# A change to a kernel

A Trainium2 kernel in raw Bass. Each change is traced through the code before it is run; then its result is given, and at the end why.

## The inputs

From the reference program:

~~~python
kernel_name = 'mk_xattn_seq_d1_seqx_r4_c0a098'
~~~

The reference program's inputs, by name, type and shape:

~~~text
x: float32 [2, 1024, 256]
ctx_768: float32 [2, 154, 192]
L0_xattn_ln1_g: float32 [256]
L0_xattn_ln1_b: float32 [256]
L0_xattn_ln2_g: float32 [256]
L0_xattn_ln2_b: float32 [256]
L0_xattn_ln3_g: float32 [256]
L0_xattn_ln3_b: float32 [256]
L0_xattn_sa_wq: float32 [256, 1024]
L0_xattn_sa_wk: float32 [256, 1024]
L0_xattn_sa_wv: float32 [256, 1024]
L0_xattn_sa_wo: float32 [1024, 256]
L0_xattn_sa_bo: float32 [256]
L0_xattn_ca_wq: float32 [256, 1024]
L0_xattn_ca_wk: float32 [192, 1024]
L0_xattn_ca_wv: float32 [192, 1024]
L0_xattn_ca_wo: float32 [1024, 256]
L0_xattn_ca_bo: float32 [256]
L0_xattn_ff_w1: float32 [256, 2048]
L0_xattn_ff_b1: float32 [2048]
L0_xattn_ff_w2: float32 [1024, 256]
L0_xattn_ff_b2: float32 [256]
~~~

## The kernel

This version passes the check below. Parts that the changes do not touch are left out, as marked.

~~~python
from contextlib import ExitStack
import concourse.bass as bass
from concourse import mybir
F32 = mybir.dt.float32
F32R = mybir.dt.float32r
ALU = mybir.AluOpType
ACT = mybir.ActivationFunctionType
AX = mybir.AxisListType
BATCH, SEQ, DM = 2, 1024, 256
DC, TC = 192, 154
HEADS, DH = 16, 64
DA = HEADS * DH
DFF = 1024
ROWS = BATCH * SEQ
P = 128
KD = DM // P
KC, PC = 2, DC // 2
HALF = 512
NBLK = ROWS // HALF
PAIRS = HEADS // 2
NPAIR = BATCH * PAIRS
EPS = 1e-5
SCALE = DH ** -0.5
class Plan:
    def __init__(self, own):
        self.own = own
        self.keys = SEQ if own else TC
        self.ks = P if own else TC // 2
        self.kt = self.keys // self.ks
        self.units = 2 * self.kt
        self.kin = KD if own else KC
        self.pin = P if own else PC
        self.kcols = [(c, min(HALF, self.keys - c)) for c in range(0, self.keys, HALF)]
        self.khalf = len(self.kcols)
        self.prep = (["K"] * self.khalf + ["Q"] * 2 + ["V"] * self.khalf + ["T"] * self.khalf + ["M"] * 2)
        self.nprep = len(self.prep)
        self.nsplit = self.khalf + 2
        self.at = {"K": 0, "Q": self.khalf, "V": self.khalf + 2, "T": 2 * self.khalf + 2, "M": 3 * self.khalf + 2}
        self.tiles = 16 * self.khalf if own else 8
        self.steps = self.order_own() if own else self.order_context()
    def order_own(self):
        nxt = {0: [("K", 0)], 1: [("K", 1)], 2: [("Q", 0)], 3: [("Q", 1)], 6: [("V", 0)], 7: [("V", 1)],
               8: [("T", 0)], 9: [("T", 1)], 12: [("M", 0)]}
        n = 0
        for u in range(5, 15):
            upto = (16 * (u - 4) + 4) // 5
            nxt.setdefault(u, [])
            nxt[u] += [("X", t) for t in range(n, upto)]
            n = upto
            if u == 9:
                nxt[u].append(("C", 0))
            if u == 14:
                nxt[u].append(("C", 1))
        out = []
        for u in range(self.units):
            if u == 0:
                out += [("M", "cur", 1), ("O", "cur", 0)]
            out.append(("S", "cur", u))
            out.append(("P", "prev", self.units - 1) if u == 0 else ("P", "cur", u - 1))
            out += {2: [("D", "prev", 1)], 4: [("Y", "prev", (1, 0))], 5: [("Y", "prev", (1, 1))],
                    10: [("D", "cur", 0)], 12: [("Y", "cur", (0, 0))], 13: [("Y", "cur", (0, 1))]}.get(u, [])
            out += [(kind, "next", a) for kind, a in nxt.get(u, [])]
            if u == 8:
                out.append(("W", "after", 0))
        return out
    def order_context(self):
        X = lambda a, b: [("X", "next", t) for t in range(a, b)]
        return [("M", "cur", 1), ("O", "cur", 0), ("S", "cur", 0), ("P", "prev", 3), ("K", "next", 0), ("Q", "next", 0),
                ("S", "cur", 1), ("P", "cur", 0), ("D", "prev", 1), ("Q", "next", 1), ("V", "next", 0), ("Y", "prev", (1, 0)),
                ("W", "after", 0),
                ("S", "cur", 2), ("P", "cur", 1), ("Y", "prev", (1, 1)), ("T", "next", 0)] + X(0, 4) + [("C", "next", 0),
                ("S", "cur", 3), ("D", "cur", 0), ("P", "cur", 2)] + X(4, 8) + [("C", "next", 1),
                ("Y", "cur", (0, 0)), ("M", "next", 0), ("Y", "cur", (0, 1))]
    def order(self, j, have):
        of = {"prev": j - 1, "cur": j, "next": j + 1, "after": j + 2}
        par = {"prev": 1, "cur": 0, "next": 1, "after": 0}
        return [(kind, of[w], a, par[w]) for kind, w, a in self.steps if w in have]
    def added(self, u):
        return (u // self.kt) * (self.kt - 1) + max(u % self.kt, 1)
SELF, CROSS = Plan(True), Plan(False)
def after(eng, sem, value):
    if not isinstance(value, int) or value > 0:
        eng.wait_ge(sem, value)
def fixed(eng, value):
    return value if isinstance(value, int) else eng.snap(value)
def bodies(eng, plan, emit):
    emit(plan.order(-1, ("next",)), 1, first=True)
    emit(plan.order(0, ("cur", "next", "after")), 0)
    with eng.Fori(1, NPAIR - 2, 2) as j:
        emit(plan.order(j, ("prev", "cur", "next", "after")), 1)
        emit(plan.order(j + 1, ("prev", "cur", "next", "after")), 0)
    emit(plan.order(NPAIR - 1, ("prev", "cur")), 1)
    emit(plan.order(NPAIR, ("prev",)), 0)
def block_kernel(nc, io, out):
    with ExitStack() as ctx:
        sem_names = {}
        def sem(name):
            sem_names[name] = ctx.enter_context(nc.semaphore(name))
            return sem_names[name]
        def sb(name, shape, dt=F32, of=ctx):
            return of.enter_context(nc.sbuf_tensor(name, shape, dt))
        xT = sb("xT", [P, KD, ROWS])
        h_hi = sb("h_hi", [P, KD, ROWS], F32R)
        h_lo = sb("h_lo", [P, KD, ROWS], F32R)
        ident = sb("ident", [P, P])
        ones = sb("ones", [P, DH])
        mean_w = sb("mean_w", [P, P])
        eps = sb("eps", [P, 1])
        NORM_V, FF_V = 3 * KD, 2 * DFF // P
        vecs = sb("vecs", [P, 3 * NORM_V + FF_V])
        vec_rows = sb("vec_rows", [3 * NORM_V + FF_V, P])
        ln_g = lambda L, k: vecs[:, L * NORM_V + k:L * NORM_V + k + 1]
        ln_b = lambda L, k: vecs[:, L * NORM_V + KD + k:L * NORM_V + KD + k + 1]
        out_b = lambda L, k: vecs[:, L * NORM_V + 2 * KD + k:L * NORM_V + 2 * KD + k + 1]
        ff_b1 = lambda f: vecs[:, 3 * NORM_V + f:3 * NORM_V + f + 1]
        psum = ctx.enter_context(nc.psum_tensor("psum", [P, 8, HALF], F32))
        attn = ExitStack()
# ... lines 118 to 124 left out
        wo_lo = [sb(f"wo_lo{b}", [P, DM], F32R, attn) for b in range(2)]
        kk = [sb(f"kk{b}", [P, 2, SEQ], F32R, attn) for b in range(2)]
        kl = [sb(f"kl{b}", [P, 2, SEQ], F32R, attn) for b in range(2)]
        qq = [sb(f"qq{b}", [P, 2, SEQ], F32R, attn) for b in range(2)]
        qm = [sb(f"qm{b}", [P, 2, SEQ], F32R, attn) for b in range(2)]
        val = [sb(f"val{b}", [P, SELF.kt, P], F32, attn) for b in range(2)]
        m_part = sb("m_part", [P, 2, 2, 4, 2], F32, attn)
        m_cols = [sb(f"m_cols{b}", [P, P], F32, attn) for b in range(2)]
# ... lines 133 to 136 left out
        valT = sb("valT", [P, 2, HALF], F32, late)
        probs = [sb(f"probs{b}", [P, 2, HALF], F32, late) for b in range(4)]
        acc = [sb(f"acc{b}", [P, 2, HALF], F32, late) for b in range(2)]
        recip = sb("recip", [P, HALF], F32, late)
# ... lines 141 to 145 left out
        x_in = sb("x_in", [P, ROWS // P, DM], F32, norm)
        c_in = sb("c_in", [CROSS.ks, BATCH * CROSS.kt, DC], F32, norm)
        cen = [sb(f"cen{b}", [P, KD, HALF], F32, norm) for b in range(2)]
        sq = [sb(f"sq{b}", [P, KD, HALF], F32, norm) for b in range(2)]
# ... lines 150 to 156 left out
        KF = DFF // P
# ... lines 158 to 191 left out
        def names(pre):
            return {n: sem(f"{pre}_{n}") for n in (
                "w_loaded", "w_hi", "w_lo", "wo_loaded", "wo_hi", "wo_lo", "prep_ready", "prep_free", "split_hi",
                "moved", "x_ready", "x_read", "m_cols", "m_moved0", "m_moved1", "s_ready", "exp_done", "pv_done", "acc_done",
                "fold_ready", "fold_free", "norm_done", "o_hi", "o_lo")}
        sems = {SELF: names("self"), CROSS: names("cross")}
# ... lines 198 to 211 left out
        W = {SELF: (io["sa_wq"], io["sa_wk"], io["sa_wv"], io["sa_wo"]),
             CROSS: (io["ca_wq"], io["ca_wk"], io["ca_wv"], io["ca_wo"])}
        SRC = {SELF: (h_hi, h_lo), CROSS: (c_hi, c_lo)}
        SC, PV, MX, PREP, FOLD = 0, 2, 4, 6, 7
        def cols(start, n):
            return bass.ds(start, n)
        block = ctx.enter_context(nc.Block())
        @block.sync
        def _(sp):
            for n in range(NBLK):
                t = HALF // P
                sp.dma_start(x_in[:, n * t:(n + 1) * t, :],
                             io["x"].rearrange("b (t p) d -> p (b t) d", p=P)[:, n * t:(n + 1) * t, :]).then_inc(s_x[n], 16)
            sp.dma_start(c_in[:], io["ctx"].rearrange("b (t p) d -> p (b t) d", p=CROSS.ks)).then_inc(s_ctx, 16)
            for i, (g, b, nb) in enumerate((("ln1_g", "ln1_b", "sa_bo"), ("ln2_g", "ln2_b", "ca_bo"), ("ln3_g", "ln3_b", "ff_b2"))):
                for v, name in enumerate((g, b, nb)):
# ... lines 228 to 230 left out
            def attention(plan, h_count):
                S = sems[plan]
                wq, wk, wv, wo = W[plan]
                def load_w(J):
                    p0 = fixed(sp, (J % PAIRS) * P)
                    after(sp, S["w_lo"], J)
                    for i, w in enumerate((wq, wk, wv)):
                        n, kin = (P, KD) if i == 0 else (plan.pin, plan.kin)
                        sp.dma_start(w_raw[0:n, i, 0:kin, :],
                                     w.rearrange("(k p) c -> p k c", p=n)[:, :, cols(p0, P)]).then_inc(S["w_loaded"], 16)
                def emit(steps, par, first=False):
                    if first:
                        if plan is SELF:
                            load_w(0)
# ... lines 245 to 248 left out
                    for kind, J, a, dp in steps:
                        b = par ^ dp
                        g = plan.nprep * J + plan.at.get(kind, 0)
                        if kind == "W":
                            load_w(J)
# ... lines 254 to 257 left out
                        elif kind in ("K", "Q"):
                            split = fixed(sp, g + a + 1)
                            if kind == "K" and a == 0:
                                after(sp, S["s_ready"], 2 * plan.units * (J - 1))
                            sp.wait_ge(S["prep_free"], split)
                            s = a if kind == "K" else 2 + a
                            c0, n = plan.kcols[a] if kind == "K" else (a * HALF, HALF)
                            both, single, lo = (kk[b], kl[b], None) if kind == "K" else (qq[b], qm[b], 1)
                            own, other = slice(0, DH), slice(DH, P)
                            for h in range(2):
# ... lines 268 to 274 left out
                        elif kind == "M":
                            sp.wait_ge(S["prep_free"], g + a + 1)
                            for h in range(2):
                                row = DH if h == 0 else 0
                                sp.dma_start(qm[b][row:row + 1, h, a * HALF:(a + 1) * HALF].rearrange("o (t c) -> o t c", t=4).bitcast(F32),
                                             m_rows[a][4 * h:4 * h + 4, :].bitcast(F32)).then_inc(S[f"m_moved{a}"], 16)
                bodies(sp, plan, emit)
# ... lines 282 to 295 left out
        def _(pe):
            def bank(n, width=HALF):
                return psum[:, n, 0:width]
            pe.wait_ge(s_const, 1)
            for n in range(NBLK):
# ... lines 301 to 310 left out
            for k in range(KC):
                for t in range(BATCH * CROSS.kt):
                    mm = pe.transpose(psum[0:PC, 6 + k, t * CROSS.ks:(t + 1) * CROSS.ks],
                                      c_in[:, t, k * PC:(k + 1) * PC], ident[0:CROSS.ks, 0:CROSS.ks])
                mm.then_inc(s_ct_ready, 1)
            def normalise(L):
# ... lines 317 to 319 left out
                else:
                    S = sems[SELF if L == 1 else CROSS]
# ... lines 322 to 333 left out
            def attention(plan, h_count):
                S = sems[plan]
                src_hi, src_lo = SRC[plan]
                def project(which, src, kin, pin, c0, n):
                    hi, lo = src
                    for k in range(kin):
                        a_hi, a_lo = w_hi[0:pin, which, k, :], w_lo[0:pin, which, k, :]
                        x_hi, x_lo = hi[0:pin, k, cols(c0, n)], lo[0:pin, k, cols(c0, n)]
                        for m, (w, x) in enumerate(((a_hi, x_hi), (a_hi, x_lo), (a_lo, x_hi))):
                            mm = pe.matmul(bank(PREP, n), w, x, start=(k == 0 and m == 0), stop=(k == kin - 1 and m == 2))
                    return mm
                def emit(steps, par, first=False):
                    if first:
                        pe.wait_ge(s_h, h_count)
                        pe.wait_ge(s_const_v, 3)
                        if plan is CROSS:
                            pe.wait_ge(s_ct, KC)
                    for kind, J, a, dp in steps:
                        b = par ^ dp
                        g = plan.nprep * J + plan.at.get(kind, 0)
                        if kind in "KQV":
                            if kind == "K" and a == 0:
                                pe.wait_ge(S["w_lo"], J + 1)
                            after(pe, S["prep_free"], g + a)
                            if kind == "Q":
                                mm = project(0, (h_hi, h_lo), KD, P, (J // PAIRS) * SEQ + a * HALF, HALF)
                            else:
                                c0, n = plan.kcols[a]
                                mm = project(1 if kind == "K" else 2, (src_hi, src_lo), plan.kin, plan.pin,
                                             (J // PAIRS) * plan.keys + c0, n)
                            mm.then_inc(S["prep_ready"], 1)
                        elif kind == "T":
                            pe.wait_ge(S["prep_free"], g + a)
                            n = plan.kt // plan.khalf
                            for t in range(n):
                                mm = pe.transpose(psum[0:plan.ks, PREP, t * P:(t + 1) * P],
                                                  valT[:, a, t * plan.ks:(t + 1) * plan.ks], ident[:])
                            mm.then_inc(S["prep_ready"], 1)
                        elif kind == "X":
                            n = plan.tiles * J + a
                            if a == 0:
                                pe.wait_ge(S["moved"], 96 * plan.nsplit * (J + 1))
                            after(pe, S["x_read"], n - 1)
                            if plan.khalf == 2:
                                half, h, t, kh = a // 16, a // 2 % 2, a // 4 % 4, a % 2
                                q0 = half * HALF + t * P
                                mm = pe.matmul(bank(MX + a % 2), qq[b][:, h, q0:q0 + P], kk[b][:, h, kh * HALF:(kh + 1) * HALF],
                                               start=True, stop=True)
                            else:
                                for h in range(2):
                                    mm = pe.matmul(psum[:, MX + a % 2, h * plan.keys:(h + 1) * plan.keys],
                                                   qq[b][:, h, a * P:(a + 1) * P], kk[b][:, h, 0:plan.keys], start=True, stop=True)
                            mm.then_inc(S["x_ready"], 1)
                        elif kind == "M":
                            pe.wait_ge(S["m_cols"], 2 * J + a + 1)
                            pe.wait_ge(S["prep_free"], g + a)
                            pe.transpose(psum[:, PREP, 0:P], m_cols[a][:], ident[:]).then_inc(S["prep_ready"], 1)
                        elif kind == "S":
                            half, kt = a // plan.kt, a % plan.kt
                            if kt == 0:
                                pe.wait_ge(S[f"m_moved{half}"], 32 * (J + 1))
                            ks = slice(kt * plan.ks, (kt + 1) * plan.ks)
                            qs = slice(half * HALF, (half + 1) * HALF)
                            for h in range(2):
                                after(pe, S["exp_done"], 2 * plan.units * J + 2 * a + h - 1)
                                pe.matmul(psum[0:plan.ks, SC + h, :], kk[b][:, h, ks], qq[b][:, h, qs], start=True, stop=False)
                                pe.matmul(psum[0:plan.ks, SC + h, :], kl[b][:, h, ks], qm[b][:, h, qs],
                                          start=False, stop=True).then_inc(S["s_ready"], 1)
                        elif kind == "P":
                            half, kt = a // plan.kt, a % plan.kt
                            if kt == 0:
                                after(pe, S["norm_done"], 2 * J + half - 1)
                            pe.wait_ge(S["exp_done"], 2 * plan.units * J + 2 * a + 2)
                            for h in range(2):
                                d = slice(h * DH, (h + 1) * DH)
                                mm = pe.matmul(psum[d, PV + half, :], val[b][0:plan.ks, kt, d], probs[a % 4][0:plan.ks, h, :],
                                               start=(kt == 0), stop=(kt == plan.kt - 1))
                            mm.then_inc(S["pv_done"], 1)
                        elif kind == "D":
                            pe.wait_ge(S["acc_done"], (plan.kt - 1) * (2 * J + a + 1))
                            after(pe, S["fold_free"], 6 * J + 3 * a)
                            for h in range(2):
                                mm = pe.matmul(psum[h * DH:(h + 1) * DH, FOLD, :], ones[0:plan.ks, :], acc[a][0:plan.ks, h, :],
                                               start=True, stop=True)
                            mm.then_inc(S["fold_ready"], 1)
                        elif kind == "Y":
                            half, m = a
                            if m == 0:
                                pe.wait_ge(S["o_lo"], 2 * J + half + 1)
                                pe.wait_ge(S["wo_lo"], J + 1)
                            pe.wait_ge(S["fold_free"], 6 * J + 3 * half + 1 + m)
                            mc = slice(m * P, (m + 1) * P)
                            pe.matmul(bank(FOLD), wo_hi[b][:, mc], o_hi[:], start=True, stop=False)
                            pe.matmul(bank(FOLD), wo_hi[b][:, mc], o_lo[:], start=False, stop=False)
                            pe.matmul(bank(FOLD), wo_lo[b][:, mc], o_hi[:], start=False, stop=True).then_inc(S["fold_ready"], 1)
                bodies(pe, plan, emit)
            def feed_forward():
                def turn(n):
                    pe.wait_ge(s_yT, n + 1)
                    after(pe, s_rows, 2 * n)
                    for t in range(4):
                        for m in range(KD):
                            mm = pe.transpose(psum[:, 6 + t // 2, (t % 2) * DM + m * P:(t % 2) * DM + (m + 1) * P],
                                              yT[:, m, t * P:(t + 1) * P], ident[:])
                        if t % 2:
                            mm.then_inc(s_turn, 1)
                def down(n, f):
                    q = KF * n + f
                    if f == 0:
                        after(pe, s_yT, n)
                    pe.wait_ge(s_hid_lo, q + 1)
                    for m in range(KD):
                        mc = slice(m * P, (m + 1) * P)
                        for i, (w, x) in enumerate(((w2_hi, hid_hi), (w2_hi, hid_lo), (w2_lo, hid_hi))):
                            mm = pe.matmul(bank(4 + m), w[:, f, mc], x[:, f % 2, :], start=(f == 0 and i == 0),
                                           stop=(f == KF - 1 and i == 2))
                    mm.then_inc(s_y, 1)
                def one(n, tail):
                    for f in range(KF):
                        q = KF * n + f
                        for c, bk, ready, read in ((DFF + f * P, 2 + f % 2, s_gate, s_gel), (f * P, f % 2, s_lin, s_hid)):
                            after(pe, read, q - 1)
                            for k in range(KD):
                                for i, (w, x) in enumerate(((w1_hi, h_hi), (w1_hi, h_lo), (w1_lo, h_hi))):
                                    mm = pe.matmul(bank(bk), w[:, k, c:c + P], x[:, k, cols(n * HALF, HALF)],
                                                   start=(k == 0 and i == 0), stop=(k == KD - 1 and i == 2))
                            mm.then_inc(ready, 1)
                        if f:
                            down(n, f - 1)
                        if f == 2 and tail:
                            turn(n - 1)
                    down(n, KF - 1)
                pe.wait_ge(s_w1_lo, 3)
                pe.wait_ge(s_h, 3 * NBLK)
                one(0, False)
                with pe.Fori(1, NBLK) as n:
                    one(n, True)
                turn(NBLK - 1)
            normalise(0)
# ... lines 473 to 478 left out
        def _(dve):
# ... lines 480 to 482 left out
            for b in range(2):
                dve.memset(m_cols[b][:], 0.0)
                dve.memset(qm[b][:].bitcast(F32), 0.0)
                dve.memset(kl[b][:].bitcast(F32), 0.0).then_inc(s_klz, 1)
                dve.wait_ge(s_klz, b + 1)
                dve.memset(kl[b][DH:DH + 1, 0, :].bitcast(F32), -1.0)
                dve.memset(kl[b][0:1, 1, :].bitcast(F32), -1.0).then_inc(s_const_v, 1)
            for n in range(NBLK):
                for k in range(KD):
# ... lines 492 to 529 left out
            def attention(plan, h_count):
                S = sems[plan]
                def emit(steps, par, first=False):
                    if first:
                        dve.wait_ge(s_h, h_count)
                        dve.wait_ge(s_bias, 2 * h_count)
                    for kind, J, a, dp in steps:
                        g = plan.nprep * J + plan.at.get(kind, 0)
                        if kind in "KQ":
                            s = a if kind == "K" else 2 + a
# ... lines 540 to 543 left out
                        elif kind == "X":
                            dve.wait_ge(S["x_ready"], plan.tiles * J + a + 1)
                            if plan.khalf == 2:
                                half, h, t, kh = a // 16, a // 2 % 2, a // 4 % 4, a % 2
                                dve.tensor_reduce(m_part[:, half, h, t, kh:kh + 1], psum[:, MX + a % 2, :], AX.X,
                                                  ALU.max).then_inc(S["x_read"], 1)
                            else:
# ... lines 551 to 561 left out
                        elif kind == "D":
# ... lines 563 to 565 left out
                            dve.wait_ge(S["fold_free"], f)
                            dve.wait_ge(S["pv_done"], plan.units * J + plan.kt * (a + 1))
                            after(dve, S["o_lo"], 2 * J + a)
                            dve.tensor_tensor(oT[:], psum[:, PV + a, :], recip[:], ALU.mult).then_inc(S["norm_done"], 1)
                        elif kind == "Y":
                            half, m = a
                            dve.wait_ge(S["fold_ready"], 6 * J + 3 * half + 2 + m)
                            x = xT[:, m, cols((J // PAIRS) * SEQ + half * HALF, HALF)]
                            dve.tensor_tensor(x, x, psum[:, FOLD, :], ALU.add).then_inc(S["fold_free"], 1)
                bodies(dve, plan, emit)
            def feed_forward():
# ... lines 577 to 582 left out
                def lo(n, f):
                    q = KF * n + f
                    dve.wait_ge(s_hid_hi, q + 1)
                    dve.tensor_tensor(hid_lo[:, f % 2, :], hid[:, f % 2, :], hid_hi[:, f % 2, :], ALU.subtract).then_inc(s_hid_lo, 1)
                def one(n):
                    for f in range(KF):
                        q = KF * n + f
                        dve.wait_ge(s_gel, q + 1)
                        dve.wait_ge(s_lin, q + 1)
                        if f >= 2 or not isinstance(n, int):
                            after(dve, s_hid_lo, q - 1)
                        dve.scalar_tensor_tensor(hid[:, f % 2, :], psum[:, f % 2, :], ff_b1(f), gel[:, f % 2, :],
# ... lines 595 to 611 left out
        def _(act):
# ... lines 613 to 626 left out
                        act.wait_ge(s_aff, KD * (NBLK * L + 2 * i + u + 1))
                        act.activation(h_hi[:, :, cols((2 * i + u) * HALF, HALF)], sq[u][:], ACT.Copy).then_inc(s_hhi, 1)
            def attention(plan, h_count):
                S = sems[plan]
                def split_w(J):
                    act.wait_ge(S["w_loaded"], 48 * (J + 1))
                    after(act, S["prep_ready"], plan.nprep * (J - 1) + plan.at["T"])
                    if plan is SELF:
                        act.activation(w_hi[:], w_raw[:], ACT.Copy).then_inc(S["w_hi"], 1)
                    else:
                        act.activation(w_hi[:, 0, :, :], w_raw[:, 0, :, :], ACT.Copy).then_inc(S["w_hi"], 1)
                        act.activation(w_hi[0:PC, 1:3, :, :], w_raw[0:PC, 1:3, :, :], ACT.Copy).then_inc(S["w_hi"], 1)
                def emit(steps, par, first=False):
                    if first:
                        split_w(0)
                    for kind, J, a, dp in steps:
                        b = par ^ dp
                        g = plan.nprep * J + plan.at.get(kind, 0)
                        if kind == "W":
                            split_w(J)
                        elif kind == "O":
                            act.wait_ge(S["wo_loaded"], 16 * (J + 1))
                            after(act, S["fold_ready"], 6 * (J - 1))
                            act.activation(wo_hi[b][:], wo_raw[:], ACT.Copy).then_inc(S["wo_hi"], 1)
                        elif kind in "KQ":
                            s = a if kind == "K" else 2 + a
                            n = plan.kcols[a][1] if kind == "K" else HALF
                            act.wait_ge(S["prep_ready"], g + a + 1)
                            if a == 0:
                                after(act, S["moved"], 96 * plan.nsplit * J)
                            act.activation(split_hi[:, s, 0:n], psum[:, PREP, 0:n], ACT.Copy).then_inc(S["split_hi"], 1)
                        elif kind == "V":
                            act.wait_ge(S["prep_ready"], g + a + 1)
                            n = plan.kcols[a][1]
                            act.activation(valT[:, a, 0:n], psum[:, PREP, 0:n], ACT.Copy).then_inc(S["prep_free"], 1)
                        elif kind == "T":
                            act.wait_ge(S["prep_ready"], g + a + 1)
                            n = plan.kt // plan.khalf
                            act.activation(val[b][0:plan.ks, a * n:(a + 1) * n, :],
                                           psum[0:plan.ks, PREP, 0:n * P].rearrange("p (t d) -> p t d", t=n),
                                           ACT.Copy).then_inc(S["prep_free"], 1)
                        elif kind == "S":
                            for h in range(2):
                                if h == 0:
                                    after(act, S["pv_done"], plan.units * J + a - 3)
                                    back = a - 4
                                    if back < 0:
                                        back += plan.units
                                        after(act, S["acc_done"], 2 * (plan.kt - 1) * (J - 1) + plan.added(back))
                                    else:
                                        after(act, S["acc_done"], 2 * (plan.kt - 1) * J + plan.added(back))
                                act.wait_ge(S["s_ready"], 2 * plan.units * J + 2 * a + h + 1)
                                act.activation(probs[a % 4][0:plan.ks, h, :], psum[0:plan.ks, SC + h, :], ACT.Exp,
                                               scale=SCALE).then_inc(S["exp_done"], 1)
                        elif kind == "D":
                            act.wait_ge(S["norm_done"], 2 * J + a + 1)
                            after(act, S["fold_ready"], 6 * J + 3 * a)
                            act.activation(o_hi[:], oT[:], ACT.Copy).then_inc(S["o_hi"], 1)
                def emit_w1(steps, par, first=False):
                    emit(steps, par, first)
                    if first:
                        split_w(1)
                bodies(act, plan, emit_w1)
            def feed_forward():
                act.wait_ge(s_vecs, 1)
                act.wait_ge(s_w1[0], 16)
                act.activation(w1_hi[:, 0, :], w1_raw[:, 0, :], ACT.Copy).then_inc(s_w1_hi, 1)
                act.wait_ge(s_w1[1], 16)
                act.activation(w1_hi[:, 1, :], w1_raw[:, 1, :], ACT.Copy).then_inc(s_w1_hi, 1)
                act.wait_ge(s_w1[2], 16)
                act.activation(w2_hi[:], w2_raw[:], ACT.Copy).then_inc(s_w1_hi, 1)
                def hi(n, f):
                    q = KF * n + f
                    act.wait_ge(s_hid, q + 1)
                    after(act, s_y, q - 1)
                    act.activation(hid_hi[:, f % 2, :], hid[:, f % 2, :], ACT.Copy).then_inc(s_hid_hi, 1)
                def store(n):
                    for r in range(2):
                        act.wait_ge(s_turn, 2 * n + r + 1)
                        after(act, s_out, 32 * n)
                        act.activation(rows_out[:, 2 * r:2 * r + 2, :],
                                       psum[:, 6 + r, :].rearrange("p (t d) -> p t d", t=2), ACT.Copy).then_inc(s_rows, 1)
                def one(n, tail):
                    for f in range(KF):
                        q = KF * n + f
                        act.wait_ge(s_gate, q + 1)
                        after(act, s_hid, q - 1)
                        act.activation(gel[:, f % 2, :], psum[:, 2 + f % 2, :], ACT.Gelu,
                                       bias=ff_b1(KF + f)).then_inc(s_gel, 1)
                        if f:
                            hi(n, f - 1)
                        if f == 3 and tail:
                            store(n - 1)
                    hi(n, KF - 1)
                one(0, False)
                with act.Fori(1, NBLK) as n:
                    one(n, True)
                store(NBLK - 1)
            normalise(0)
            attention(SELF, NBLK)
            normalise(1)
            attention(CROSS, 2 * NBLK)
            normalise(2)
            feed_forward()
        @block.gpsimd
        def _(pool):
            pool.memset(ident[:], 0.0).then_inc(s_identz, 1)
            pool.wait_ge(s_identz, 1)
            pool.affine_select(out=ident[:], in_=ident[:], compare_op=ALU.not_equal, fill=1.0, base=0,
                               pattern=[[-1, P]], channel_multiplier=1).then_inc(s_const, 1)
            def attention(plan, h_count):
                S = sems[plan]
                def split_w(J):
                    if plan is SELF:
                        pool.wait_ge(S["w_hi"], J + 1)
                        pool.tensor_tensor(w_lo[:], w_raw[:], w_hi[:], ALU.subtract).then_inc(S["w_lo"], 1)
                    else:
                        pool.wait_ge(S["w_hi"], 2 * J + 2)
                        pool.tensor_tensor(w_lo[:, 0, :, :], w_raw[:, 0, :, :], w_hi[:, 0, :, :], ALU.subtract)
                        pool.tensor_tensor(w_lo[0:PC, 1:3, :, :], w_raw[0:PC, 1:3, :, :], w_hi[0:PC, 1:3, :, :],
                                           ALU.subtract).then_inc(S["w_lo"], 1)
                def emit(steps, par, first=False):
                    if first:
                        split_w(0)
                    for kind, J, a, dp in steps:
                        b = par ^ dp
                        if kind == "W":
                            split_w(J)
                        elif kind == "O":
                            pool.wait_ge(S["wo_hi"], J + 1)
                            pool.tensor_tensor(wo_lo[b][:], wo_raw[:], wo_hi[b][:], ALU.subtract).then_inc(S["wo_lo"], 1)
                        elif kind == "S":
                            half, kt = a // plan.kt, a % plan.kt
                            if kt == 0:
                                continue
                            now, last = probs[a % 4][0:plan.ks], probs[(a - 1) % 4][0:plan.ks]
                            total = acc[half][0:plan.ks]
                            if kt == 1:
                                after(pool, S["fold_ready"], 6 * (J - 1) + 3 * half + 1)
                            else:
                                pool.wait_ge(S["acc_done"], 2 * (plan.kt - 1) * J + plan.added(a) - 1)
                            pool.wait_ge(S["exp_done"], 2 * plan.units * J + 2 * a + 2)
                            pool.tensor_tensor(total, last if kt == 1 else total, now, ALU.add).then_inc(S["acc_done"], 1)
                        elif kind == "D":
                            pool.wait_ge(S["o_hi"], 2 * J + a + 1)
                            pool.tensor_tensor(o_lo[:], oT[:], o_hi[:], ALU.subtract).then_inc(S["o_lo"], 1)
                def emit_w1(steps, par, first=False):
                    emit(steps, par, first)
                    if first:
                        split_w(1)
                bodies(pool, plan, emit_w1)
            attention(SELF, NBLK)
            attention(CROSS, 2 * NBLK)
_NAMES = {"x": "x", "ctx_768": "ctx"}
_PREFIX = "L0_xattn_"
_INS = ["x", "ctx_768"] + [_PREFIX + n for n in (
    "ln1_g", "ln1_b", "ln2_g", "ln2_b", "ln3_g", "ln3_b", "sa_wq", "sa_wk", "sa_wv", "sa_wo", "sa_bo",
    "ca_wq", "ca_wk", "ca_wv", "ca_wo", "ca_bo", "ff_w1", "ff_b1", "ff_w2", "ff_b2")]
def kernel(**inputs):
    import numpy as _np
    import concourse.bacc as _bacc
    from concourse import mybir as _mybir
    from concourse.bass_utils import run_bass_kernel_spmd as _run
    nc = _bacc.Bacc("TRN2", target_bir_lowering=False, num_devices=1)
    arrays, io = {}, {}
    for name in _INS:
        a = _np.ascontiguousarray(inputs[name])
        arrays[f"in_{name}"] = a
        io[_NAMES.get(name, name.removeprefix(_PREFIX))] = nc.dram_tensor(
            f"in_{name}", a.shape, _mybir.dt.from_np(a.dtype), kind="ExternalInput").ap()
    out = nc.dram_tensor("out", (BATCH, SEQ, DM), _mybir.dt.float32, kind="ExternalOutput").ap()
    block_kernel(nc, io, out)
    r = _run(nc, [arrays], core_ids=[0])
    return r.results[0]["out"]
~~~

## The check

Each version is built for the chip and then run in the instruction-level simulator with its race detector on. The run must end, and the outputs must be finite and agree with the reference within bounds. A version can fail by a data race, a semaphore race, a deadlock, NaN or inf, wrong values, a read of memory that it has not written, or a refusal by the build. The simulator fills memory that was never written with NaN and refuses most reads of bytes that still belong to an earlier tile. The race detector takes semaphore waits and drains, with what follows from them, as order. Queue order serves between TensorE's matmuls and transposes, except in the row-tile case below; on another engine it does not order a compute instruction's write after an earlier compute instruction's read, whatever the distance. It also counts as data races, when nothing orders them, two engines on one PSUM bank and 32-partition quadrant, reads included; two matmuls from different row tiles of one tiling mode into one bank and quadrant; and two Pool instructions in which different Q7 cores both read or both write the same 16 partitions, the cores being counted from each operand's start partition. A wait on an engine's compute instruction covers its earlier compute instructions. Most reads of SBUF or PSUM bytes last written under another tensor's name are refused, padding included.

## Change 1, to the kernel above

~~~diff
--- before.py
+++ after.py
@@ -39,38 +39,28 @@
         self.tiles = 16 * self.khalf if own else 8
         self.steps = self.order_own() if own else self.order_context()
     def order_own(self):
-        nxt = {0: [("K", 0)], 1: [("K", 1)], 2: [("Q", 0)], 3: [("Q", 1)], 6: [("V", 0)], 7: [("V", 1)],
-               8: [("T", 0)], 9: [("T", 1)], 12: [("M", 0)]}
-        n = 0
-        for u in range(5, 15):
-            upto = (16 * (u - 4) + 4) // 5
-            nxt.setdefault(u, [])
-            nxt[u] += [("X", t) for t in range(n, upto)]
-            n = upto
-            if u == 9:
-                nxt[u].append(("C", 0))
-            if u == 14:
-                nxt[u].append(("C", 1))
+        first = {0: [("M", "cur", 1), ("O", "cur", 0)]}
+        extra = {0: [("K", "next", 0)], 1: [("Y", "prev", (0, 0)), ("K", "next", 1)],
+                 2: [("Y", "prev", (0, 1)), ("Q", "next", 0)], 3: [("Q", "next", 1)],
+                 4: [("D", "prev", 1), ("V", "next", 0)], 5: [("V", "next", 1)], 6: [("T", "next", 0)],
+                 7: [("Y", "prev", (1, 0)), ("T", "next", 1)], 8: [("Y", "prev", (1, 1)), ("W", "after", 0)],
+                 9: [("C", "next", 0)], 11: [("M", "next", 0)], 13: [("C", "next", 1)], 14: [("D", "cur", 0)]}
         out = []
         for u in range(self.units):
-            if u == 0:
-                out += [("M", "cur", 1), ("O", "cur", 0)]
-            out.append(("S", "cur", u))
-            out.append(("P", "prev", self.units - 1) if u == 0 else ("P", "cur", u - 1))
-            out += {2: [("D", "prev", 1)], 4: [("Y", "prev", (1, 0))], 5: [("Y", "prev", (1, 1))],
-                    10: [("D", "cur", 0)], 12: [("Y", "cur", (0, 0))], 13: [("Y", "cur", (0, 1))]}.get(u, [])
-            out += [(kind, "next", a) for kind, a in nxt.get(u, [])]
-            if u == 8:
-                out.append(("W", "after", 0))
+            x = [("X", "next", 4 * (u - 6) + i) for i in range(4)] if 6 <= u < 14 else []
+            out += first.get(u, []) + x[0:1] + [("S", "cur", (u, 0))] + x[1:2] + [("S", "cur", (u, 1))] + x[2:3]
+            out += [("P", "prev", self.units - 1) if u == 0 else ("P", "cur", u - 1)] + x[3:4] + extra.get(u, [])
         return out
     def order_context(self):
-        X = lambda a, b: [("X", "next", t) for t in range(a, b)]
-        return [("M", "cur", 1), ("O", "cur", 0), ("S", "cur", 0), ("P", "prev", 3), ("K", "next", 0), ("Q", "next", 0),
-                ("S", "cur", 1), ("P", "cur", 0), ("D", "prev", 1), ("Q", "next", 1), ("V", "next", 0), ("Y", "prev", (1, 0)),
-                ("W", "after", 0),
-                ("S", "cur", 2), ("P", "cur", 1), ("Y", "prev", (1, 1)), ("T", "next", 0)] + X(0, 4) + [("C", "next", 0),
-                ("S", "cur", 3), ("D", "cur", 0), ("P", "cur", 2)] + X(4, 8) + [("C", "next", 1),
-                ("Y", "cur", (0, 0)), ("M", "next", 0), ("Y", "cur", (0, 1))]
+        def x(t):
+            return [("X", "next", t)]
+        def s(u):
+            return [("S", "cur", (u, 0)), ("S", "cur", (u, 1))]
+        return ([("M", "cur", 1), ("O", "cur", 0)] + s(0) + [("K", "next", 0), ("P", "prev", 3), ("D", "prev", 1), ("Q", "next", 0)]
+                + s(1) + [("P", "cur", 0), ("Q", "next", 1), ("V", "next", 0), ("W", "after", 0)]
+                + s(2) + [("Y", "prev", (1, 0)), ("P", "cur", 1), ("T", "next", 0)] + x(0) + x(1) + [("Y", "prev", (1, 1))]
+                + x(2) + s(3) + [("D", "cur", 0)] + x(3) + [("C", "next", 0)] + x(4) + [("P", "cur", 2)] + x(5)
+                + [("M", "next", 0)] + x(6) + x(7) + [("C", "next", 1), ("Y", "cur", (0, 0)), ("Y", "cur", (0, 1))])
     def order(self, j, have):
         of = {"prev": j - 1, "cur": j, "next": j + 1, "after": j + 2}
         par = {"prev": 1, "cur": 0, "next": 1, "after": 0}
@@ -389,16 +379,16 @@
                             pe.wait_ge(S["prep_free"], g + a)
                             pe.transpose(psum[:, PREP, 0:P], m_cols[a][:], ident[:]).then_inc(S["prep_ready"], 1)
                         elif kind == "S":
-                            half, kt = a // plan.kt, a % plan.kt
-                            if kt == 0:
+                            u, h = a
+                            half, kt = u // plan.kt, u % plan.kt
+                            if kt == 0 and h == 0:
                                 pe.wait_ge(S[f"m_moved{half}"], 32 * (J + 1))
                             ks = slice(kt * plan.ks, (kt + 1) * plan.ks)
                             qs = slice(half * HALF, (half + 1) * HALF)
-                            for h in range(2):
-                                after(pe, S["exp_done"], 2 * plan.units * J + 2 * a + h - 1)
-                                pe.matmul(psum[0:plan.ks, SC + h, :], kk[b][:, h, ks], qq[b][:, h, qs], start=True, stop=False)
-                                pe.matmul(psum[0:plan.ks, SC + h, :], kl[b][:, h, ks], qm[b][:, h, qs],
-                                          start=False, stop=True).then_inc(S["s_ready"], 1)
+                            after(pe, S["exp_done"], 2 * plan.units * J + 2 * u + h - 1)
+                            pe.matmul(psum[0:plan.ks, SC + h, :], kk[b][:, h, ks], qq[b][:, h, qs], start=True, stop=False)
+                            pe.matmul(psum[0:plan.ks, SC + h, :], kl[b][:, h, ks], qm[b][:, h, qs],
+                                      start=False, stop=True).then_inc(S["s_ready"], 1)
                         elif kind == "P":
                             half, kt = a // plan.kt, a % plan.kt
                             if kt == 0:
@@ -666,18 +656,14 @@
                                            psum[0:plan.ks, PREP, 0:n * P].rearrange("p (t d) -> p t d", t=n),
                                            ACT.Copy).then_inc(S["prep_free"], 1)
                         elif kind == "S":
-                            for h in range(2):
-                                if h == 0:
-                                    after(act, S["pv_done"], plan.units * J + a - 3)
-                                    back = a - 4
-                                    if back < 0:
-                                        back += plan.units
-                                        after(act, S["acc_done"], 2 * (plan.kt - 1) * (J - 1) + plan.added(back))
-                                    else:
-                                        after(act, S["acc_done"], 2 * (plan.kt - 1) * J + plan.added(back))
-                                act.wait_ge(S["s_ready"], 2 * plan.units * J + 2 * a + h + 1)
-                                act.activation(probs[a % 4][0:plan.ks, h, :], psum[0:plan.ks, SC + h, :], ACT.Exp,
-                                               scale=SCALE).then_inc(S["exp_done"], 1)
+                            u, h = a
+                            if h == 0:
+                                after(act, S["pv_done"], plan.units * J + u - 3)
+                                pair, back = (J, u - 4) if u >= 4 else (J - 1, u - 4 + plan.units)
+                                after(act, S["acc_done"], 2 * (plan.kt - 1) * pair + plan.added(back))
+                            act.wait_ge(S["s_ready"], 2 * plan.units * J + 2 * u + h + 1)
+                            act.activation(probs[u % 4][0:plan.ks, h, :], psum[0:plan.ks, SC + h, :], ACT.Exp,
+                                           scale=SCALE).then_inc(S["exp_done"], 1)
                         elif kind == "D":
                             act.wait_ge(S["norm_done"], 2 * J + a + 1)
                             after(act, S["fold_ready"], 6 * J + 3 * a)
@@ -756,16 +742,17 @@
                             pool.wait_ge(S["wo_hi"], J + 1)
                             pool.tensor_tensor(wo_lo[b][:], wo_raw[:], wo_hi[b][:], ALU.subtract).then_inc(S["wo_lo"], 1)
                         elif kind == "S":
-                            half, kt = a // plan.kt, a % plan.kt
-                            if kt == 0:
+                            u, h = a
+                            half, kt = u // plan.kt, u % plan.kt
+                            if kt == 0 or h == 0:
                                 continue
-                            now, last = probs[a % 4][0:plan.ks], probs[(a - 1) % 4][0:plan.ks]
+                            now, last = probs[u % 4][0:plan.ks], probs[(u - 1) % 4][0:plan.ks]
                             total = acc[half][0:plan.ks]
                             if kt == 1:
                                 after(pool, S["fold_ready"], 6 * (J - 1) + 3 * half + 1)
                             else:
-                                pool.wait_ge(S["acc_done"], 2 * (plan.kt - 1) * J + plan.added(a) - 1)
-                            pool.wait_ge(S["exp_done"], 2 * plan.units * J + 2 * a + 2)
+                                pool.wait_ge(S["acc_done"], 2 * (plan.kt - 1) * J + plan.added(u) - 1)
+                            pool.wait_ge(S["exp_done"], 2 * plan.units * J + 2 * u + 2)
                             pool.tensor_tensor(total, last if kt == 1 else total, now, ALU.add).then_inc(S["acc_done"], 1)
                         elif kind == "D":
                             pool.wait_ge(S["o_hi"], 2 * J + a + 1)
~~~

### Trace

1. Hunks in diff order.
 - `order_own`: new step list. X tiles move to u = 6..13, four per unit, placed around two S sub-steps. D, Y, V, T, C and M shift. Touches the order of every attention semaphore and PSUM banks 0-7.
 - `order_context`: the same kind of list for CROSS, with `s(u)` giving two S sub-steps.
 - PE `S`: argument is `(u, h)`, one head per step; banks 0 and 1, `s_ready`, `exp_done`, `m_moved*`.
 - Act `S`: one head per step; `probs[u % 4]`, `pv_done`, `acc_done`, `exp_done`. The `back` branch is rewritten with `pair`.
 - Pool `S`: works only at h = 1; `acc[half]`, `acc_done`.

2. Counts that assume an order. `fold_ready` and `fold_free` count 6J + 3·half + {D, Y0, Y1}. The new own list gives: D cur 0 at u=14; Y prev (0,0) at u=1 and (0,1) at u=2 of the next iteration; D prev 1 at u=4; Y prev (1,0) at u=7 and (1,1) at u=8; then D at u=14 again. That is D0, Y00, Y01, D1, Y10, Y11, once each. CROSS: D prev 1, Y(1,0), Y(1,1), D cur 0, Y cur (0,0), Y cur (0,1). Same cycle.

3. Prep counts, own: K0 K1 Q0 Q1 at u=0..3, V0 V1 at 4 and 5, T0 T1 at 6 and 7, M0 at 11, M1 at the head of the next iteration before K0. `at` is K 0, Q 2, V 4, T 6, M 8, so it agrees. CROSS: K, Q0, Q1, V, T, M0, then M1; `at` is 0, 1, 3, 4, 5, and it agrees.

4. X counts. Own, u=6 gives tiles 0..3 and u=13 gives 28..31, in ascending order: 32 = `16 * khalf`. CROSS has x(0)..x(7) ascending, 8. `after(pe, S["x_read"], n - 1)` at n=2 waits for 1, so tile 0 has left bank 4 before tile 2 writes it. C0 sits after tile 15 (u=9) and after x(3); C1 after 31 and x(7). The C body is left out, but each half's tiles precede its C.

5. Ends of the loop. j=-1 keeps only "next"; j=0 has no "prev", so no Y comes without its D. At j=15 "prev" and "cur" stay; j=16 gives P15, Y00, Y01, D1, Y10, Y11 for pair 15 in own. Every pair therefore gets all six fold steps. Parity of "prev" is `par ^ 1`, so Y prev (0,0) reads `wo_hi` of J-1 while O cur writes the other buffer.

6. Is `wo_hi[b]` overwritten while the later Y still needs it? O for J+1 waits `fold_ready` 6J, which is Y(J-1,1,1), issued at u=8 of iteration J. O(J+1) is at the next head. `wo_lo` follows through `wo_hi`. Closed by `after(act, S["fold_ready"], 6 * (J - 1))`.

7. PE S. Sub-step (u, h) waits `2*units*J + 2u + h - 1`. Own J=0: (1,0) waits 1, exp of (0,0), bank 0; (1,1) waits 2, bank 1. The start and stop matmuls of a head remain adjacent, and the X between heads goes to bank 4 or 5. `m_moved` is waited at (0,0) and (8,0); h=1 follows on PE.

8. Act S. Own, J=1, u=0: back = 12, waits `acc_done` 14·0 + added(12) = 7+4 = 11. Previously the same. u=15: 14J + added(11) = 14J+10. u=4: added(0)=1, which covers the kt=1 add that also reads unit 0. J=0, u=3: -14+14 = 0, skipped. CROSS J=1: u=0..3 waits 1, 1, 2, 2. `pv_done` 16J+u-3 counts P(J,u-4), issued at unit u-3. h=1 needs no wait of its own, since act waited one step before.

9. Pool S. At h=1 it waits `exp_done` 2·units·J+2u+2, both heads. With kt=1, half 1 in iteration J it waits `fold_ready` 6(J-1)+4, D(J-1,1), now at u=4, while the add is at u=9. Half 0 waits 6(J-1)+1, D at u=14 of J-1. The exp for the next unit may run ahead, but into another of four slots. Closed.

10. Can a wait reach forward in the shared list, making a cycle? P(J,8) at u=9 waits `norm_done` 2J, D(J-1,1) at u=4. P(J,0) at u=1 waits 2J-1, D at u=14 before. D(J,0) on DVE waits `pv_done` 16J+8; P7 is at u=8. PE D waits `acc_done` 7(2J+1), pool unit 7. Y(J-1,0,0) at u=1 waits `o_lo` 2J-1 from u=14. X tile 0 at u=6 waits `moved` for K/Q of u=0..3. W at u=8 waits `prep_ready` through V1 at u=5. M0 at u=11 waits C0 at u=9. CROSS: D prev 1 follows P prev 3; D cur 0 follows P cur 1 and needs `pv_done` 4J+2; P cur 2 needs D prev 1; W follows V; M0 follows C0. All point backwards.

11. Same-engine write after read, which queue order does not cover. `oT`: DVE waits `o_lo` 2J+a, and pool waited `o_hi`, so both readers are covered. `o_hi`: act waits `fold_ready` 6J+3a. `recip`: its write is left out, but PE D comes after the previous Y m=0, which waited `o_lo` and hence the previous multiply; the printed order keeps that chain available through `fold_ready`. `m_part`: X(J+1,0) comes after PE M(J,0), which waited `m_cols`; half 1's first X (tile 16 at u=10, CROSS x(4)) comes after PE M(J,1) at the iteration head. Each DVE X waits `x_ready`, so the C reads are ordered.

12. `val[b]` for J+1 shares the buffer of J-1. Act T at u=6 waits `prep_ready` from a PE transpose issued after P(J-1,15) at u=0. The Trainium skill's TensorE page states that matmuls complete in program order, so that read is done. In CROSS, T next 0 follows P prev 3 likewise. P(J+1,0) reads `val` after PE M waited `prep_free` past T. `valT` is written by act V only after a V projection that follows the earlier T transposes.

13. `kk`, `kl`, `qq` and `qm` of J+1 against S(J-1): SP waits `s_ready` 2·units·(J-1) with J the next pair, so all S of J-1 are done. The M move into `qm` follows a PE transpose later than those S. `prep_free` has act and DVE increments, yet each PREP use waits for the previous one, so they stay serial. `moved` for the next pair cannot begin before PE's X has passed its wait, as PE K comes later.

14. PSUM banks by role: S 0/1, PV 2/3, X 4/5, prep 6, fold 7; none is shared anew. D(J,0) reading bank 2 at u=14 overlaps P in bank 3. Under the PSUM page's bank × quadrant rule of the Trainium skill, different banks are clean. Bank 2 is rewritten only after `norm_done`.

15. Left out: DVE C and M, SP O and the K/Q moves, the normalise waits. SP's own relative order (M, O, K, Q, W, M) is unchanged in both plans. The own and CROSS tails end in D1, Y10, Y11 as before, with the same final counts. No printed consumer takes an S argument as a plain integer any more.

16. Forecast: no fault found. The riskiest new placement is D(J,0) at u=14 with its Y in the next iteration, as it stretches the life of `o_hi`. It is closed by `after(dve, S["o_lo"], 2 * J + a)` and the two `fold_ready` waits on act. What remains is the risk of unseen C and normalise lines.

Verdict before the run: it passes the check (chance of passing: 88 in 100).

### Result

The version passed the check.

## Why change 1 passed

A near version deadlocked:

~~~text
DeadlockException: Deadlock detected!
simulate(): machine quiescent with 63 timeline(s) still parked — deadlock:
  core 0 I-2296: parked on SemWait { wait: SyncWait { sync_type: semaphore, id: 159, ant_name: Some("cross_prep_free"), wait_mode: sem_ge_imm, wait_value: Some(3), wait_reg: None }, receive_overhead_ns: 29 }
  core 0 I-2316: parked on 
~~~

From that version to this one:

~~~diff
--- before.py
+++ after.py
@@ -58,5 +58,5 @@
             return [("S", "cur", (u, 0)), ("S", "cur", (u, 1))]
         return ([("M", "cur", 1), ("O", "cur", 0)] + s(0) + [("K", "next", 0), ("P", "prev", 3), ("D", "prev", 1), ("Q", "next", 0)]
-                + s(1) + [("V", "next", 0), ("P", "cur", 0), ("Q", "next", 1), ("W", "after", 0)]
+                + s(1) + [("P", "cur", 0), ("Q", "next", 1), ("V", "next", 0), ("W", "after", 0)]
                 + s(2) + [("Y", "prev", (1, 0)), ("P", "cur", 1), ("T", "next", 0)] + x(0) + x(1) + [("Y", "prev", (1, 1))]
                 + x(2) + s(3) + [("D", "cur", 0)] + x(3) + [("C", "next", 0)] + x(4) + [("P", "cur", 2)] + x(5)
~~~

The easiest break was the CROSS preparation order. The ring at bank PREP counts by position: `self.at` gives K 0, Q 1, V 3, T 4, M 5 when `khalf` is 1. PE waits `after(pe, S["prep_free"], g + a)`, so for pair 0 it waits 0 at K, 1 at Q0, 2 at Q1 and 3 at V. `order_context` must therefore list Q1 before V, and it does: `("Q", "next", 1), ("V", "next", 0)`.

The near version listed V first, then P and Q1. In that order only K and Q0 can free the bank before V, so `prep_free` can reach 2, while V asks for 3. The third increment belongs to Q1, which sits behind V in the PE list, so the cycle closes. The message shows a wait on `cross_prep_free` with value 3. The parked instruction is likely PE's V. SP's wait for Q1, `split = fixed(sp, g + a + 1)`, has value 3 too, and the message does not name the engine.

The deciding rule comes from the code: a counted wait encodes a list position. The own list keeps K, Q, V, T, M as well. The simulator pass settles nothing about a chip; none was run.

The trace in hindsight. Step 3 decided it: it set the K, Q0, Q1, V, T, M0, M1 order against `at` for both plans, which is exactly what the near version broke. Steps 2 and 10 did the same for the fold ring and the cross-engine waits. Step 10's list of waits does not include V's `prep_free` wait; step 3 covers it. Steps 11, 13 and 15 rest partly on left-out lines: the write of `recip`, the C body, and the DVE K/Q and SP moves. The pass settles those doubts for the simulator and its race detector.

To carry over. When a step list is reordered and waits compute their value from a fixed position table such as `at`, check that the steps sharing that semaphore still appear in the table's order, in each plan.
